# A change to a kernel

A Trainium2 kernel in raw Bass for eight cores. Each change is traced through the code before it is run; then its result is given, and at the end why.

## The inputs

From the reference program:

~~~python
kernel_name = 'mk_xattn_seq_d2_seqx_r8_c4b142'
~~~

The reference program's inputs, by name, type and shape, before any split over the cores:

~~~text
x: float32 [16, 256, 128]
ctx_768: float32 [16, 64, 96]
L0_xattn_pre_w1: float32 [96, 128]
L0_xattn_pre_w2: float32 [128, 128]
L0_xattn_norm_w: float32 [4, 128]
L0_xattn_in_proj_w: float32 [4, 512, 128]
L0_xattn_conv_w: float32 [4, 256, 4]
L0_xattn_conv_b: float32 [4, 256]
L0_xattn_x_proj_w: float32 [4, 40, 256]
L0_xattn_dt_proj_w: float32 [4, 256, 8]
L0_xattn_dt_proj_b: float32 [4, 256]
L0_xattn_A_log: float32 [4, 256, 16]
L0_xattn_D_param: float32 [4, 256]
L0_xattn_out_proj_w: float32 [4, 128, 256]
L0_xattn_final_norm_w: float32 [128]
L1_xattn_Wq1: float32 [128, 1024]
L1_xattn_Wk1: float32 [128, 1024]
L1_xattn_Wv1: float32 [128, 1024]
L1_xattn_Wo1: float32 [1024, 128]
L1_xattn_bo1: float32 [128]
L1_xattn_Wq2: float32 [128, 1024]
L1_xattn_Wk2: float32 [96, 1024]
L1_xattn_Wv2: float32 [96, 1024]
L1_xattn_Wo2: float32 [1024, 128]
L1_xattn_bo2: float32 [128]
L1_xattn_Wp: float32 [128, 1024]
L1_xattn_bp: float32 [1024]
L1_xattn_Wf: float32 [512, 128]
L1_xattn_bf: float32 [128]
L1_xattn_g1: float32 [128]
L1_xattn_b1: float32 [128]
L1_xattn_g2: float32 [128]
L1_xattn_b2: float32 [128]
L1_xattn_g3: float32 [128]
L1_xattn_b3: float32 [128]
~~~

## The kernel

This version passes the check below. Parts that the changes do not touch are left out, as marked.

~~~python
import concourse.bass as bass
from concourse import mybir
from contextlib import ExitStack
fp32 = mybir.dt.float32
ALU = mybir.AluOpType
ACT = mybir.ActivationFunctionType
AX = mybir.AxisListType
CORES = 8
P = 128
B = 16 // CORES
S = 256
SC = 64
T = S + SC
CD = 96
L = 4
DI = 256
NH = DI // P
NS = 16
DC = 4
DR = 8
EPS = 1e-5
BANK = 512
SIZES = [3, 3, 3, 3, 3, 1]
NG = len(SIZES)
STARTS = [sum(SIZES[:g]) for g in range(NG)]
PIECES = [(h, STARTS[g], n) for h in range(NH) for g, n in enumerate(SIZES)]
NP = len(PIECES)
STEPS = L * B
RING = 6
HRING = 8
PRING = 2
POOL_PIECES = (2, 4, 10)
DVE_PIECES = tuple(i for i in range(NP) if i not in POOL_PIECES)
NPOOL, NDVE = len(POOL_PIECES), len(DVE_PIECES)
BC = 2 * NS
XPW = BC + DR
DTROW = BC
U_RMS, U_XI, U_XP, U_Z, U_DT = 0, 1, 3, (4, 5), 6
NU = 8
CH_NORM, CH_BIAS, CH_D, NCH = 0, 1, 1 + NH, 1 + 2 * NH
def mamba_phase(nc, H, X, XN, vec, eye, ones, ctxT, dram):
    ctx = ExitStack()
    with ctx:
        def sb(name, shape, dt=fp32):
            return ctx.enter_context(nc.sbuf_tensor(name, shape, dt))
        def sem(name):
            return ctx.enter_context(nc.semaphore(name))
        eps, nil = sb("eps", [P, 1]), sb("nil", [P, max(SIZES), 1])
        ip = sb("ip", [P, L, 2 * DI])
        cw = sb("cw", [P, L, DC, DI])
        Wxp = sb("Wxp", [P, L, NH, XPW])
        Wdt = sb("Wdt", [P, L, DI])
        Wop = sb("Wop", [P, L, NH, P])
        ch = sb("ch", [P, L, NCH])
        A = sb("A", [P, L * NH * NS])
        dg = sb("dg", [P, 2, NH, P])
        sq = sb("sq", [P, T])
        rs = sb("rs", [P, T])
        xn = sb("xn", [P, T + DC - 1])
        F = sb("F", [P, T])
        u = sb("u", [P, 2, NH, T])
        sz = sb("sz", [P, 2, NH, T])
        dt = sb("dt", [P, 2, NH, T])
        dtu = sb("dtu", [P, 2, NH, T])
        Bb = sb("Bb", [P, NS, T])
        Cb = sb("Cb", [P, 2, NS, T])
        dA = sb("dA", [P, RING, max(SIZES), T])
        dB = sb("dB", [P, PRING, max(SIZES), T])
        hs = sb("hs", [P, HRING, max(SIZES), T])
        yg = sb("yg", [P, NH, T])
        w1, w2, pre = hs[0:CD, HRING - 1, 0, 0:P], hs[:, HRING - 1, 1, 0:P], hs[:, HRING - 1, 2, 0:B * SC]
        psB = [ctx.enter_context(nc.psum_tensor(f"psB{i}", [P, 2 * BANK], fp32)) for i in range(2)]
        psY = ctx.enter_context(nc.psum_tensor("psY", [P, BANK], fp32))
        psV = ctx.enter_context(nc.psum_tensor("psV", [P, BANK], fp32))
        psP = [ctx.enter_context(nc.psum_tensor(f"psP{i}", [P, BANK], fp32)) for i in range(2)]
        pre_in, x_in, small_in, eye_in = sem("pre_in"), sem("x_in"), sem("small_in"), sem("eye_in")
        front_in = [sem(f"front_in{l}") for l in range(L)]
        proj_in = [sem(f"proj_in{l}") for l in range(L)]
        later_in = sem("later_in")
        rows_stored = sem("rows_stored")
        b_in = [sem(f"b_in{g}") for g in range(NG)]
        c_in = [[sem(f"c_in{par}_{g}") for g in range(NG)] for par in range(2)]
        consts_set, zero_set, idle_set = sem("consts_set"), sem("zero_set"), sem("idle_set")
        pre_mm, pre_act = sem("pre_mm"), sem("pre_act")
        folded, a_exp, a_ready = sem("folded"), sem("a_exp"), sem("a_ready")
        h_updated, sq_ready, rstd_ready, xn_ready = sem("h_updated"), sem("sq_ready"), sem("rstd_ready"), sem("xn_ready")
        proj_done, proj_evac = sem("proj_done"), sem("proj_evac")
        dtu_ready, v_ready = sem("dtu_ready"), sem("v_ready")
        drive_done, pdrive_done = sem("drive_done"), sem("pdrive_done")
        dA_ready, pdA_ready, scan_done = sem("dA_ready"), sem("pdA_ready"), sem("scan_done")
        dg_set, z_done, reduce_done, g_ready = sem("dg_set"), sem("z_done"), sem("reduce_done"), sem("g_ready")
        out_done = sem("out_done")
        fin_sq, fin_sum, fin_ln, fin_rs = sem("fin_sq"), sem("fin_sum"), sem("fin_ln"), sem("fin_rs")
        fin_x, fin_xc, fin_scaled = sem("fin_x"), sem("fin_xc"), sem("fin_scaled")
        block = ctx.enter_context(nc.Block())
        def first_needed(U):
            return SC if U // B == L - 1 else 0
        def seq(U):
            return H[:, U % B, :]
        def drives(U, i):
            return U * NDVE + DVE_PIECES.index(i) + 1
        def pdrives(U, i):
            return U * NPOOL + POOL_PIECES.index(i) + 1
        def flat(t, n):
            return t[:, 0:n * T].rearrange("p (n t) -> p n t", t=T)
        fb = (STEPS - 2) % B
        fsq, frs, fxc, fsum = sq[:, 0:S], rs[:, 0:S], xn[:, 0:S], psP[1][:, 0:S]
        @block.sync
        def _(sp):
            for dst, src in ((w1, dram["pre_w1"]), (ctxT[:], dram["ctxT"]), (w2, dram["pre_w2"])):
                sp.dma_start(dst, src).then_inc(pre_in, 16)
            sp.dma_start(H[:, :, SC:T], dram["xT"]).then_inc(x_in, 16)
            for dst, src in ((ones[:], dram["ones"]), (ch[:], dram["ch"]), (A[:], dram["al"])):
                sp.dma_start(dst, src).then_inc(small_in, 16)
            def front_weights(l):
                for dst, src in ((ip[:, l], dram["ip"][l]), (cw[:, l], dram["cw"](l))):
                    sp.dma_start(dst, src).then_inc(front_in[l], 16)
            def proj_weights(l):
                for dst, src in ((Wxp[:, l], dram["xp"][l]), (Wdt[DTROW:DTROW + DR + 1, l], dram["dtw"][l]),
                                 (Wop[:, l], dram["op"][l])):
                    sp.dma_start(dst, src).then_inc(proj_in[l], 16)
            def spread(f):
                t0 = first_needed(f)
                sp.wait_ge(proj_evac, f * NU + U_XP + 1)
                sp.dma_start(dram["bc"][f], F[0:BC, :]).then_inc(rows_stored, 16)
                sp.wait_ge(rows_stored, 16 * (f + 1))
                def b_rows(g):
                    n0, n = STARTS[g], SIZES[g]
                    if f >= 1:
                        if NG + g in POOL_PIECES:
                            sp.wait_ge(pdrive_done, pdrives(f - 1, NG + g))
                        else:
                            sp.wait_ge(drive_done, drives(f - 1, NG + g))
                    sp.dma_start(Bb[:, n0:n0 + n, :],
                                 dram["bc"][f:f + 1, n0:n0 + n, :].broadcast_to([P, n, T])).then_inc(b_in[g], 16)
                def c_rows(g):
                    n0, n = STARTS[g], SIZES[g]
                    if f >= 2:
                        sp.wait_ge(z_done, (f - 2) * NP + NG + g + 1)
                    sp.dma_start(Cb[:, f % 2, n0:n0 + n, t0:],
                                 dram["bc"][f:f + 1, NS + n0:NS + n0 + n, t0:].broadcast_to([P, n, T - t0])
                                 ).then_inc(c_in[f % 2][g], 16)
                for g in range(4):
                    b_rows(g)
                c_rows(0)
                b_rows(4)
                b_rows(5)
                for g in range(1, NG):
                    c_rows(g)
            front_weights(0)
            proj_weights(0)
            sp.dma_start(eye[:], dram["eye"]).then_inc(eye_in, 16)
            front_weights(1)
            front_weights(2)
            for f in range(STEPS):
                spread(f)
                if f + 1 < L:
                    if f + 1 > 2:
                        front_weights(f + 1)
                    proj_weights(f + 1)
                elif f + 1 == L:
                    for dst, src in dram["later"]:
                        sp.dma_start(dst, src).then_inc(later_in, 16)
            sp.wait_ge(later_in, 16 * len(dram["later"]))
        @block.gpsimd
        def _(pool):
            nc.gpsimd.memset(eps[:], EPS)
            nc.gpsimd.memset(nil[:], 0.0)
            nc.gpsimd.memset(xn[:, 0:DC - 1], 0.0).then_inc(consts_set, 1)
            def times_u(f, h):
                pool.wait_ge(proj_evac, f * NU + U_DT + h + 1)
                if f >= 2:
                    pool.wait_ge(v_ready, (f - 2) * NH + h + 1)
                nc.gpsimd.tensor_tensor(dtu[:, f % 2, h], dt[:, f % 2, h], u[:, f % 2, h],
                                        ALU.mult).then_inc(dtu_ready, 1)
            def drive(U, i):
                h, n0, n = PIECES[i]
                k = pdrives(U, i) - 1
                pool.wait_ge(b_in[i % NG], 16 * (U + 1))
                pool.wait_ge(dtu_ready, U * NH + h + 1)
                if k >= PRING:
                    before = (k - PRING) // NPOOL * NP + POOL_PIECES[(k - PRING) % NPOOL]
                    pool.wait_ge(scan_done, before + 1)
                nc.gpsimd.tensor_tensor(dB[:, k % PRING, 0:n], Bb[:, n0:n0 + n, :],
                                        dtu[:, U % 2, h:h + 1, :].broadcast_to([P, n, T]),
                                        ALU.mult).then_inc(pdrive_done, 1)
            def times_c(U, i):
                h, n0, n = PIECES[i]
                t0 = first_needed(U)
                if h == 0:
                    pool.wait_ge(c_in[U % 2][i], 16 * (U // 2 + 1))
                pool.wait_ge(scan_done, U * NP + i + 1)
                r = (U * NP + i) % HRING
                nc.gpsimd.tensor_tensor(hs[:, r, 0:n, t0:], hs[:, r, 0:n, t0:], Cb[:, U % 2, n0:n0 + n, t0:],
                                        ALU.mult).then_inc(z_done, 1)
            def fold(l):
                pool.wait_ge(front_in[l], 16 * 2)
                nc.gpsimd.tensor_tensor(cw[:, l], ip[:, l, 0:DI].unsqueeze(1).broadcast_to([P, DC, DI]), cw[:, l],
                                        ALU.mult).then_inc(folded, 1)
            def skip_weights(l):
                if l >= 2:
                    pool.wait_ge(reduce_done, (l - 1) * B * NP)
                nc.gpsimd.tensor_tensor(dg[:, l % 2], eye[:].unsqueeze(1).broadcast_to([P, NH, P]),
                                        ch[:, l, CH_D:CH_D + NH].unsqueeze(2).broadcast_to([P, NH, P]),
                                        ALU.mult).then_inc(dg_set, 1)
            pool.wait_ge(folded, 1)
            fold(1)
            for h in range(NH):
                times_u(0, h)
            fold(2)
            pool.wait_ge(small_in, 16 * 3)
            pool.wait_ge(eye_in, 16)
            skip_weights(0)
            skip_weights(1)
            for U in range(STEPS):
                f = U + 1
                drive(U, 2)
                if U > 0:
                    times_u(U, 1)
                times_c(U, 0)
                drive(U, 4)
                for i in range(1, 7):
                    times_c(U, i)
                if U % B == 0 and 2 <= U // B + 1 < L:
                    if U // B + 1 > 2:
                        fold(U // B + 1)
                    skip_weights(U // B + 1)
                times_c(U, 7)
                drive(U, 10)
                if f < STEPS:
                    times_u(f, 0)
                times_c(U, 8)
                times_c(U, 9)
                times_c(U, 10)
                times_c(U, 11)
        @block.scalar
        def _(act):
            act.wait_ge(pre_mm, 1)
            nc.scalar.activation(pre, psP[0][:, 0:B * SC], ACT.Silu).then_inc(pre_act, 1)
            act.wait_ge(pre_mm, 2)
            nc.scalar.activation(H[:, :, 0:SC], psP[1][:, 0:B * SC].rearrange("p (b t) -> p b t", t=SC),
                                 ACT.Copy).then_inc(pre_act, 1)
            nc.scalar.preload_act_table_set("natural_log_exp_and_others")
            act.wait_ge(consts_set, 1)
            act.wait_ge(small_in, 16 * 3)
            nc.scalar.activation(A[:], A[:], ACT.Exp).then_inc(a_exp, 1)
            act.wait_ge(a_exp, 1)
            nc.scalar.activation(A[:], A[:], ACT.Copy, scale=-1.0).then_inc(a_ready, 1)
            def evac(f, q, out, func=ACT.Identity, t0=0, **kw):
                act.wait_ge(proj_done, f * NU + q + 1)
                nc.scalar.activation(out, psP[q % 2][:out.shape[0], t0:T], func, **kw).then_inc(proj_evac, 1)
            def square(f):
                if f < B:
                    act.wait_ge(x_in, 16)
                    act.wait_ge(pre_act, 2)
                    nc.scalar.activation(sq[:], seq(f), ACT.Square).then_inc(sq_ready, 1)
                else:
                    act.wait_ge(out_done, f - B + 1)
                    nc.scalar.activation(sq[:], psP[1][:, 0:T], ACT.Square).then_inc(sq_ready, 1)
            def residual(U):
                t0 = first_needed(U)
                act.wait_ge(out_done, U + 1)
                nc.scalar.activation(seq(U)[:, t0:], psP[1][:, t0:T], ACT.Copy).then_inc(h_updated, 1)
            def rstd(f):
                evac(f, U_RMS, rs[:], ACT.Ln, scale=1.0 / P, bias=eps[:])
                act.wait_ge(proj_evac, f * NU + U_RMS + 1)
                nc.scalar.activation(psP[U_RMS][:, 0:T], rs[:], ACT.Exp, scale=-0.5).then_inc(rstd_ready, 1)
            def front_out(f):
                par, l, t0 = f % 2, f // B, first_needed(f)
                nc.scalar.preload_act_table_set("silu_and_others")
                if f >= 2:
                    act.wait_ge(g_ready, (f - 1) * NH)
                for h in range(NH):
                    evac(f, U_XI + h, u[:, par, h, :], ACT.Silu, bias=ch[:, l, CH_BIAS + h:CH_BIAS + h + 1])
                if f >= 1:
                    act.wait_ge(rows_stored, 16 * f)
                evac(f, U_XP, F[0:XPW, :])
                for h in range(NH):
                    evac(f, U_Z[h], sz[:, par, h, t0:], ACT.Silu, t0)
                nc.scalar.preload_act_table_set("softplus")
                if f >= 2:
                    act.wait_ge(dtu_ready, (f - 1) * NH)
                    act.wait_ge(dA_ready, (f - 1) * NDVE)
                    act.wait_ge(pdA_ready, (f - 1) * NPOOL)
                for h in range(NH):
                    evac(f, U_DT + h, dt[:, par, h], ACT.Softplus)
                nc.scalar.preload_act_table_set("natural_log_exp_and_others")
            def drive_input(U, h):
                act.wait_ge(dtu_ready, U * NH + h + 1)
                if U > 0 or h > 0:
                    act.wait_ge(drive_done, drives(U, NG - 1) if h else drives(U - 1, NP - 1))
                nc.scalar.activation(psV[:, 0:T], dtu[:, U % 2, h], ACT.Copy).then_inc(v_ready, 1)
            def decay(U, i):
                h, n0, n = PIECES[i]
                l = U // B
                act.wait_ge(proj_evac, U * NU + U_DT + h + 1)
                if i in POOL_PIECES:
                    act.wait_ge(scan_done, U * NP + i - 1)
                    dst, ready = flat(psB[i % 2], n), pdA_ready
                    nc.scalar.activation(dst[:, :, 0:1], nil[:, 0:n], ACT.Copy)
                else:
                    k = drives(U, i) - 1
                    if k >= RING:
                        before = (k - RING) // NDVE * NP + DVE_PIECES[(k - RING) % NDVE]
                        act.wait_ge(scan_done, before + 1)
                    dst, ready = dA[:, k % RING, 0:n], dA_ready
                for m in range(n):
                    a = (l * NH + h) * NS + n0 + m
                    last = nc.scalar.activation(dst[:, m, 1:T], dt[:, U % 2, h, 1:T], ACT.Exp, scale=A[:, a:a + 1])
                last.then_inc(ready, 1)
            def fin_square(j):
                if j == 0:
                    act.wait_ge(h_updated, STEPS - 1)
                else:
                    act.wait_ge(fin_xc, 1)
                nc.scalar.activation(fsq, fxc if j else H[:, fb, SC:T], ACT.Square).then_inc(fin_sq, 1)
            def fin_deviation(j):
                act.wait_ge(fin_sum, (1, 3)[j])
                nc.scalar.activation(frs, fsum, ACT.Ln, bias=eps[:], scale=1.0 / P).then_inc(fin_ln, 1)
                act.wait_ge(fin_ln, j + 1)
                nc.scalar.activation(frs, frs, ACT.Exp, scale=-0.5).then_inc(fin_rs, 1)
            act.wait_ge(a_ready, 1)
            square(0)
            rstd(0)
            front_out(0)
            decay(0, 0)
            drive_input(0, 0)
            decay(0, 1)
            for U in range(STEPS):
                f = U + 1
                for i in (3, 5, 6, 2, 7, 8, 9):
                    decay(U, i)
                if f < STEPS:
                    square(f)
                    if U > 0:
                        residual(U - 1)
                    rstd(f)
                decay(U, 4)
                drive_input(U, 1)
                if f < STEPS:
                    front_out(f)
                else:
                    residual(U - 1)
                    fin_square(0)
                    fin_deviation(0)
                    fin_square(1)
                    fin_deviation(1)
                decay(U, 10)
                decay(U, 11)
# ... lines 350 to 355 left out
        def _(dve):
# ... lines 357 to 360 left out
            def normalise(f):
                dve.wait_ge(rstd_ready, f + 1)
                if f >= B:
                    dve.wait_ge(h_updated, f - B + 1)
                l = f // B
                nc.vector.scalar_tensor_tensor(xn[:, DC - 1:], seq(f), ch[:, l, CH_NORM:CH_NORM + 1], psP[U_RMS][:, 0:T],
                                               ALU.mult, ALU.mult).then_inc(xn_ready, 1)
            def gate(U, h):
                t0 = first_needed(U)
                dve.wait_ge(reduce_done, U * NP + (h + 1) * NG)
                nc.vector.tensor_tensor(yg[:, h, t0:], sz[:, U % 2, h, t0:], psY[:, t0:T], ALU.mult).then_inc(g_ready, 1)
            def drive(U, i):
                h, n0, n = PIECES[i]
                dve.wait_ge(b_in[i % NG], 16 * (U + 1))
                dve.wait_ge(v_ready, U * NH + h + 1)
                if U * NP + i >= 2:
                    dve.wait_ge(scan_done, U * NP + i - 1)
                nc.vector.tensor_tensor(flat(psB[i % 2], n), Bb[:, n0:n0 + n, :],
                                        psV[:, 0:T].unsqueeze(1).broadcast_to([P, n, T]),
                                        ALU.mult).then_inc(drive_done, 1)
# ... lines 381 to 388 left out
                    dve.wait_ge(pdA_ready, k + 1)
                    drive = dB[:, k % PRING, 0:n].rearrange("p n t -> p (n t)")
                else:
                    k = drives(U, i) - 1
                    dve.wait_ge(drive_done, k + 1)
                    dve.wait_ge(dA_ready, k + 1)
                    decays = dA[:, k % RING, 0:n].rearrange("p n t -> p (n t)")
                nc.vector.tensor_tensor_scan(hs[:, (U * NP + i) % HRING, 0:n].rearrange("p n t -> p (n t)"),
                                             decays, drive, 0.0, ALU.mult, ALU.add).then_inc(scan_done, 1)
            def fin_norm():
                dve.wait_ge(later_in, 16 * len(dram["later"]))
                dve.wait_ge(fin_rs, 1)
                nc.vector.scalar_tensor_tensor(X[:, fb], H[:, fb, SC:T], vec[:, V_FN:V_FN + 1], frs, ALU.mult,
                                               ALU.mult).then_inc(fin_x, 1)
            def fin_centre():
                dve.wait_ge(fin_sum, 2)
                nc.vector.scalar_tensor_tensor(fxc, fsum, -1.0 / P, X[:, fb], ALU.mult, ALU.add).then_inc(fin_xc, 1)
            def fin_scale():
                dve.wait_ge(fin_rs, 2)
                nc.vector.scalar_tensor_tensor(fxc, fxc, vec[:, V_G:V_G + 1], frs, ALU.mult,
                                               ALU.mult).then_inc(fin_scaled, 1)
                dve.wait_ge(fin_scaled, 1)
                nc.vector.tensor_scalar(XN[:, fb], fxc, vec[:, V_B:V_B + 1], None, ALU.add)
            dve.wait_ge(small_in, 16 * 3)
            dve.wait_ge(front_in[0], 16 * 2)
            nc.vector.tensor_tensor(cw[:, 0], ip[:, 0, 0:DI].unsqueeze(1).broadcast_to([P, DC, DI]), cw[:, 0],
                                    ALU.mult).then_inc(folded, 1)
            dve.wait_ge(consts_set, 1)
            normalise(0)
            drive(0, 0)
            scan(0, 0)
            drive(0, 1)
            for U in range(STEPS):
                f = U + 1
                if U > 0:
                    scan(U, 0)
                scan(U, 1)
                if U > 0:
                    gate(U - 1, 1)
                drive(U, 3)
                scan(U, 2)
                scan(U, 3)
                if f < STEPS:
                    normalise(f)
                drive(U, 5)
                scan(U, 4)
                if f == STEPS:
# ... lines 436 to 453 left out
                if f < STEPS:
                    drive(f, 0)
                    drive(f, 1)
            gate(STEPS - 1, 1)
        @block.tensor
        def _(pe):
            def keep_warm(n):
                data = hs[:, 0, 0:2].rearrange("p n t -> p (n t)")
                for _ in range(n):
                    nc.tensor.matmul(psB[1][:, 0:BANK], data[:, 0:P], data[:, 0:BANK], start=True, stop=True)
            def keep_busy(n):
                for _ in range(n):
                    nc.tensor.matmul(psP[0][:], ones[:], ip[:, 0, :], start=True, stop=True)
            pe.wait_ge(idle_set, 1)
            keep_warm(2)
            pe.wait_ge(pre_in, 16 * 3)
            nc.tensor.matmul(psP[0][:, 0:B * SC], w1, ctxT[:], start=True, stop=True).then_inc(pre_mm, 1)
            pe.wait_ge(pre_act, 1)
            nc.tensor.matmul(psP[1][:, 0:B * SC], w2, pre, start=True, stop=True).then_inc(pre_mm, 1)
            keep_warm(2)
            pe.wait_ge(pre_act, 2)
            pe.wait_ge(consts_set, 1)
            pe.wait_ge(zero_set, 1)
            pe.wait_ge(small_in, 16 * 3)
            def use(f, q):
                if f * NU + q >= 2:
                    pe.wait_ge(proj_evac, f * NU + max(q - 1, 0))
                return psP[q % 2]
            def rms(f):
                bank = use(f, U_RMS)
                pe.wait_ge(sq_ready, f + 1)
                nc.tensor.matmul(bank[:, 0:T], ones[:], sq[:], start=True, stop=True).then_inc(proj_done, 1)
            def in_x(f, h):
                bank = use(f, U_XI + h)
                pe.wait_ge(xn_ready, f + 1)
                pe.wait_ge(folded, f // B + 1)
                for t in range(DC):
                    last = nc.tensor.matmul(bank[:, 0:T], cw[:, f // B, t, h * P:(h + 1) * P], xn[:, t:t + T],
                                            start=(t == 0), stop=(t == DC - 1))
                last.then_inc(proj_done, 1)
            def in_z(f, h):
                t0 = first_needed(f)
                bank = use(f, U_Z[h])
                nc.tensor.matmul(bank[:, t0:T], ip[:, f // B, DI + h * P:DI + (h + 1) * P], xn[:, DC - 1 + t0:],
                                 start=True, stop=True).then_inc(proj_done, 1)
            def x_proj(f):
                bank = use(f, U_XP)
                pe.wait_ge(proj_evac, f * NU + U_XI + NH)
                pe.wait_ge(proj_in[f // B], 16 * 3)
                for h in range(NH):
                    last = nc.tensor.matmul(bank[0:XPW, 0:T], Wxp[:, f // B, h, :], u[:, f % 2, h, :],
                                            start=(h == 0), stop=(h == NH - 1))
                last.then_inc(proj_done, 1)
            def dt_proj(f, h):
                bank = use(f, U_DT + h)
                pe.wait_ge(proj_evac, f * NU + U_XP + 1)
                rows = slice(DTROW, DTROW + DR + 1)
                nc.tensor.matmul(bank[:, 0:T], Wdt[rows, f // B, h * P:(h + 1) * P], F[rows, :],
                                 start=True, stop=True).then_inc(proj_done, 1)
            def reduce(U, i):
                h, n0, n = PIECES[i]
                t0 = first_needed(U)
                if n0 == 0:
                    if U > 0 or h > 0:
                        pe.wait_ge(g_ready, U * NH + h)
                    pe.wait_ge(dg_set, U // B + 1)
                    nc.tensor.matmul(psY[:, t0:T], dg[:, U // B % 2, h, :], u[:, U % 2, h, t0:], start=True, stop=False)
# ... lines 521 to 525 left out
            def out_proj(U, h):
                t0 = first_needed(U)
                if h == 0:
                    pe.wait_ge(proj_evac, min(U + 2, STEPS) * NU)
                    if U == STEPS - 1:
                        pe.wait_ge(fin_ln, 2)
                    nc.tensor.matmul(psP[1][:, t0:T], eye[:], seq(U)[:, t0:], start=True, stop=False)
                pe.wait_ge(g_ready, U * NH + h + 1)
                last = nc.tensor.matmul(psP[1][:, t0:T], Wop[:, U // B, h, :], yg[:, h, t0:],
                                        start=False, stop=(h == NH - 1))
                if h == NH - 1:
                    last.then_inc(out_done, 1)
            def fin_sums(j):
                if j == 0:
                    pe.wait_ge(h_updated, STEPS - 1)
                if j == 1:
                    pe.wait_ge(fin_x, 1)
                else:
                    pe.wait_ge(fin_sq, 1 + j // 2)
                nc.tensor.matmul(fsum, ones[:], X[:, fb] if j == 1 else fsq, start=True, stop=True).then_inc(fin_sum, 1)
            rms(0)
            keep_warm(2)
# ... lines 548 to 553 left out
            dt_proj(0, 1)
            pe.wait_ge(eye_in, 16)
            for U in range(STEPS):
                f = U + 1
# ... lines 558 to 588 left out
HEADS = 16
DH = 64
INNER = HEADS * DH
PAIRS = HEADS // 2
QT = S // P
FFI = 4 * P
FC = FFI // P
TOK = B * S
QSCALE = DH ** -0.5
V_FN, V_G, V_B, V_BO, V_BF, V_BP, NVEC = 0, 1, 4, 7, 9, 10, 18
NQKV = 12
RINGP = 4
HALF = PAIRS // 2
CG = 2 * QT
def attention_phase(nc, H, X, XN, eye, ones, ctxT, vec, wq, wk, wv, wo, load, ca, ff, out):
    ctx = ExitStack()
    with ctx:
        def sb(name, shape):
            return ctx.enter_context(nc.sbuf_tensor(name, shape, fp32))
        def sem(name):
            return ctx.enter_context(nc.semaphore("at_" + name))
        def bank(name):
            return ctx.enter_context(nc.psum_tensor("at_" + name, [P, BANK], fp32))
# ... lines 612 to 621 left out
        oT = sb("oT", [P, 2, PAIRS, S])
        kT, vT = sb("kT", [P, PAIRS, B * SC]), sb("vT", [P, PAIRS, B * SC])
        G = sb("G", [P, B, PAIRS, 2, SC])
        VW = sb("VW", [P, B, PAIRS, P])
        cmax = sb("cmax", [P, CG, HEADS // 2])
        csum, cinv = sb("csum", [P, CG, HEADS // 2]), sb("cinv", [P, CG, HEADS // 2])
        cp = sb("cp", [P, CG, HEADS // 2, SC])
        cpT = sb("cpT", [P, 2, HALF, S])
        gl, m = sb("gl", [P, B, FC, S]), sb("m", [P, B, FC, S])
# ... lines 631 to 650 left out
        NJ = B * PAIRS
        NH2 = B * HEADS
        NC = B * CG
        def ln(which, b):
            return which * B + b - 1
        def cunit(n):
            return n // CG, n % CG // QT, n % QT
        def gate_bank(b, two):
            return bO[two] if b == 0 else (bR, bW)[two]
        @block.sync
        def _(sp):
            for dst, src in load[0]:
                sp.dma_start(dst, src).then_inc(ca_in, 16)
            for dst, src in load[1]:
                sp.dma_start(dst, src).then_inc(ff_in, 16)
            for b in range(B):
                sp.wait_ge(y_done, b + 1)
                sp.dma_start(out[:, b * S:(b + 1) * S], y[:, b]).then_inc(stored, 16)
            sp.wait_ge(ca_in, 16 * len(load[0]))
            sp.wait_ge(ff_in, 16 * len(load[1]))
            sp.wait_ge(stored, 16 * B)
        @block.gpsimd
        def _(pool):
            nc.gpsimd.memset(eps[:], EPS).then_inc(eps_set, 1)
            nc.gpsimd.tensor_tensor(hsq[:], H[:, 1, SC:T], H[:, 1, SC:T], ALU.mult).then_inc(h_sq, 1)
            def normalise(h):
                pool.wait_ge(rinv_done, h + 1)
                r = h % RINGP
                nc.gpsimd.tensor_tensor(pr[:, r], pr[:, r], rinv[:, :, h % HEADS:h % HEADS + 1].broadcast_to([P, QT, S]),
                                        ALU.mult).then_inc(norm_done, 1)
            def cnormalise(n):
                pool.wait_ge(cinv_done, n + 1)
                t = cp[:, n % CG]
                nc.gpsimd.tensor_tensor(t, t, cinv[:, n % CG, :].unsqueeze(2).broadcast_to([P, HEADS // 2, SC]),
                                        ALU.mult).then_inc(cnorm_done, 1)
            for h in range(NH2):
                normalise(h)
            for n in range(NC):
                cnormalise(n)
        @block.tensor
        def _(pe):
            def rms():
                pe.wait_ge(h_sq, 1)
                nc.tensor.matmul(bS[1][:, 0:S], ones[:], hsq[:], start=True, stop=True).then_inc(h_sum, 1)
            def mean(which, b):
                if which == 0:
                    pe.wait_ge(x_ready, b)
                    dst = bT[b]
                else:
                    pe.wait_ge(wo_evac if which == 1 else co_evac, b + 1)
                    dst = bR
                nc.tensor.matmul(dst[:, 0:S], ones[:], X[:, b], start=True, stop=True).then_inc(mean_sum, 1)
            def variance(which, b):
                pe.wait_ge(sq_ready, ln(which, b) + 1)
                dst = bO[b] if which == 0 else bR
                nc.tensor.matmul(dst[:, 0:S], ones[:], xsq[:, b], start=True, stop=True).then_inc(var_sum, 1)
            def proj_bank(b, n):
                return bW if b == 0 and n % 2 else bR
# ... lines 709 to 729 left out
            def scores(h):
                b, p2, lo = h // HEADS, h % HEADS // 2, h % 2 * DH
                if h >= 2:
                    pe.wait_ge(exp_done, h - 1)
                if h % HEADS == 0:
                    pe.wait_ge(q_evac, b * 4 + 4)
                    pe.wait_ge(kv_evac, b * 8 + 8)
                for t in range(QT):
                    last = nc.tensor.matmul(bS[h % 2][:, t * S:(t + 1) * S], q[lo:lo + DH, b % 2, p2, t * P:(t + 1) * P],
                                            k[lo:lo + DH, b % 2, p2, :], start=True, stop=True)
                last.then_inc(s_done, 1)
            def transposes(h):
                if h >= 2:
                    pe.wait_ge(t_evac, h - 1)
                pe.wait_ge(norm_done, h + 1)
                for kt in range(QT):
                    for t in range(QT):
                        last = nc.tensor.transpose(bT[h % 2][:, kt * S + t * P:kt * S + (t + 1) * P],
                                                   pr[:, h % RINGP, t, kt * P:(kt + 1) * P], eye[:])
                last.then_inc(t_done, 1)
# ... lines 750 to 760 left out
            def output(b):
                pe.wait_ge(o_evac, (b + 1) * PAIRS)
                for p2 in range(PAIRS):
                    last = nc.tensor.matmul(bW[:, 0:S], wo[:, p2, :], oT[:, b % 2, p2, :],
                                            start=(p2 == 0), stop=(p2 == PAIRS - 1))
                last.then_inc(wo_done, 1)
            def context_kv(w, part, dst):
                for i in range(HALF):
                    c = (part * HALF + i) * P
                    last = nc.tensor.matmul(dst[:, i * B * SC:(i + 1) * B * SC], w[:, c:c + P], ctxT[:],
                                            start=True, stop=True)
                last.then_inc(ctx_done, 1)
            def context_g(part):
                for i in range(HALF):
                    for e, dst in enumerate((bR, bW)):
                        lo, p2 = e * DH, part * HALF + i
                        last = nc.tensor.matmul(dst[:, i * B * SC:(i + 1) * B * SC], wq2[lo:lo + DH, p2, :],
                                                kT[lo:lo + DH, p2, :], start=True, stop=True)
                last.then_inc(ctx_done, 1)
            def context_vw(r):
# ... lines 781 to 787 left out
                for i in range(HALF):
                    for e in range(2):
                        lo, p2 = e * DH, part * HALF + i
                        last = nc.tensor.matmul(bO[e][lo:lo + DH, i * P:(i + 1) * P], vT[lo:lo + DH, p2, b * SC:(b + 1) * SC],
                                                wo2[lo:lo + DH, p2, :], start=True, stop=True)
                last.then_inc(ctx_done, 1)
# ... lines 794 to 805 left out
            def ctransposes(n):
                if n < 2:
                    pe.wait_ge(t_evac, NH2)
                else:
                    pe.wait_ge(ct_evac, n - 1)
                pe.wait_ge(cnorm_done, n + 1)
                for i in range(HALF):
                    last = nc.tensor.transpose(bT[n % 2][:, i * P:(i + 1) * P],
                                               cp[:, n % CG, 2 * i:2 * i + 2, :].rearrange("p e s -> p (e s)"), eye[:])
                last.then_inc(ct_done, 1)
# ... lines 816 to 828 left out
            def chunks(b, two, dst, first):
                for e in range(2):
                    lo = first + (2 * two + e) * P
                    last = nc.tensor.matmul(dst[:, e * S:(e + 1) * S], wp[:, lo:lo + P], XN[:, b], start=True, stop=True)
                return last
            def gate(b, two):
                if two == 0:
                    pe.wait_ge(xn_ready, ln(2, b) + 1)
                    if b == 0:
                        pe.wait_ge(ctx_act, 10)
                        pe.wait_ge(ctx_dve, 6)
                elif b > 0:
                    pe.wait_ge(co_evac, B)
                chunks(b, two, gate_bank(b, two), FFI).then_inc(g_done, 1)
            def value(b, two):
                if b == 0:
                    pe.wait_ge(csub_done, NC)
                else:
                    pe.wait_ge(m_done, (b - 1) * FC + 2 * two + 2)
                chunks(b, two, bS[two], 0).then_inc(a_done, 1)
            def feed(b):
                if b == 0:
                    pe.wait_ge(ct_evac, NC)
                for c in range(FC):
                    pe.wait_ge(m_done, b * FC + c + 1)
                    last = nc.tensor.matmul(bT[b][:, 0:S], wf[:, c, :], m[:, b, c, :], start=(c == 0), stop=(c == FC - 1))
                last.then_inc(f_done, 1)
# ... lines 856 to 943 left out
        def _(act):
            act.wait_ge(eps_set, 1)
            def rsqrt_mean(i, r, src, summed, logged, ready):
                act.wait_ge(summed, i + 1)
                nc.scalar.activation(r, src[:, 0:S], ACT.Ln, bias=eps[:], scale=1.0 / P).then_inc(logged, 1)
                act.wait_ge(logged, i + 1)
                nc.scalar.activation(r, r, ACT.Exp, scale=-0.5).then_inc(ready, 1)
            def square(which, b):
                act.wait_ge(xc_ready, ln(which, b) + 1)
                nc.scalar.activation(xsq[:, b], xc[:, b], ACT.Square).then_inc(sq_ready, 1)
            def deviation(which, b):
                rsqrt_mean(ln(which, b), rs[:, b], bO[b] if which == 0 else bR, var_sum, ln_done, rs_ready)
            def q_out(b, n):
                act.wait_ge(proj_done, b * NQKV + n + 1)
                src = bW if b == 0 and n % 2 else bR
                nc.scalar.activation(q[:, b % 2, 2 * n:2 * n + 2, :].rearrange("p a s -> p (a s)"), src[:],
                                     ACT.Copy, scale=QSCALE).then_inc(q_evac, 1)
            def probabilities(h):
                act.wait_ge(max_done, h + 1)
                if h >= RINGP:
                    act.wait_ge(t_done, h - RINGP + 1)
                for t in range(QT):
                    last = nc.scalar.activation(pr[:, h % RINGP, t, :], bS[h % 2][:, t * S:(t + 1) * S], ACT.Exp,
                                                bias=nmax[:, h % HEADS, t:t + 1],
                                                accum_out=rsum[:, t, h % HEADS:h % HEADS + 1])
                last.then_inc(exp_done, 1)
            def heads_out(J):
                act.wait_ge(av_done, J + 1)
                nc.scalar.activation(oT[:, J // PAIRS % 2, J % PAIRS, :], bO[J % 2][:, 0:S], ACT.Copy).then_inc(o_evac, 1)
            def keys_out(part):
                act.wait_ge(ctx_done, part + 1)
                nc.scalar.activation(kT[:, part * HALF:(part + 1) * HALF].rearrange("p a s -> p (a s)"),
                                     (bR, bW)[part][:], ACT.Copy, scale=QSCALE).then_inc(ctx_act, 1)
            def g_out(part):
                act.wait_ge(ctx_done, 5 + part)
                for e, src in enumerate((bR, bW)):
                    nc.scalar.activation(G[:, :, part * HALF:(part + 1) * HALF, e, :].rearrange("p b a s -> p a b s"),
                                         src[:].rearrange("p (a b s) -> p a b s", b=B, s=SC), ACT.Copy).then_inc(ctx_act, 1)
            def vw_out(r):
                act.wait_ge(ctx_done, 7 + r)
                nc.scalar.activation(VW[0:DH, r // 2, r % 2 * HALF:(r % 2 + 1) * HALF, :].rearrange("p a d -> p (a d)"),
                                     bO[0][0:DH, :], ACT.Copy).then_inc(ctx_act, 1)
            def cexponentials(n):
                act.wait_ge(csub_done, n + 1)
                t = cp[:, n % CG].rearrange("p h s -> p (h s)")
                nc.scalar.activation(t, t, ACT.Exp).then_inc(cexp_done, 1)
            def cprobs_out(n):
                b, part, t = cunit(n)
                act.wait_ge(ct_done, n + 1)
                if 2 * b + part >= 2:
                    act.wait_ge(co_half, 2 * b + part - 1)
                nc.scalar.activation(cpT[:, (2 * b + part) % 2, :, t * P:(t + 1) * P],
                                     bT[n % 2][:].rearrange("p (a s) -> p a s", s=P), ACT.Copy).then_inc(ct_evac, 1)
            def gelu(b):
                for c in range(FC):
                    act.wait_ge(g_done, b * FC // 2 + c // 2 + 1)
                    nc.scalar.activation(gl[:, b, c, :], gate_bank(b, c // 2)[:, c % 2 * S:(c % 2 + 1) * S], ACT.Gelu,
                                         bias=vec[:, V_BP + FC + c:V_BP + FC + c + 1]).then_inc(gelu_done, 1)
# ... lines 1002 to 1056 left out
        def _(dve):
            def rmsnorm(b):
                dve.wait_ge(h_rs, b)
                nc.vector.scalar_tensor_tensor(X[:, b], H[:, b, SC:T], vec[:, V_FN:V_FN + 1], hrs[:],
                                               ALU.mult, ALU.mult).then_inc(x_ready, 1)
            def centre(which, b):
                dve.wait_ge(mean_sum, ln(which, b) + 1)
                src = bT[b] if which == 0 else bR
                nc.vector.scalar_tensor_tensor(xc[:, b], src[:, 0:S], -1.0 / P, X[:, b],
                                               ALU.mult, ALU.add).then_inc(xc_ready, 1)
            def scale_shift(which, b):
                i = ln(which, b)
                dve.wait_ge(rs_ready, i + 1)
                nc.vector.scalar_tensor_tensor(xc[:, b], xc[:, b], vec[:, V_G + which:V_G + which + 1], rs[:, b],
                                               ALU.mult, ALU.mult).then_inc(scaled, 1)
                dve.wait_ge(scaled, i + 1)
                nc.vector.tensor_scalar(XN[:, b], xc[:, b], vec[:, V_B + which:V_B + which + 1], None,
                                        ALU.add).then_inc(xn_ready, 1)
            def kv_out(b, n):
                dve.wait_ge(proj_done, b * NQKV + 4 + n + 1)
                if n < 4:
                    dst = k[:, b % 2, 2 * n:2 * n + 2, :].rearrange("p a s -> p (a s)")
                else:
                    dst = v[:, b % 2, (n - 4) // 2, n % 2 * BANK:(n % 2 + 1) * BANK]
                src = bW if b == 0 and n % 2 else bR
                nc.vector.tensor_copy(dst, src[:]).then_inc(kv_evac, 1)
            def maximum(h):
                dve.wait_ge(s_done, h + 1)
                nc.vector.tensor_reduce(nmax[:, h % HEADS, :], bS[h % 2][:].rearrange("p (t s) -> p t s", s=S), axis=AX.X,
                                        op=ALU.max, negate=True).then_inc(max_done, 1)
            def inverse(h):
                dve.wait_ge(exp_done, h + 1)
                c = slice(h % HEADS, h % HEADS + 1)
                nc.vector.reciprocal(rinv[:, :, c], rsum[:, :, c]).then_inc(rinv_done, 1)
            def probs_out(h):
                dve.wait_ge(t_done, h + 1)
                if h >= RINGP:
                    dve.wait_ge(av_done, h // 2 - 1)
                nc.vector.tensor_copy(prT[:, h % RINGP].rearrange("p a s -> p (a s)"), bT[h % 2][:]).then_inc(t_evac, 1)
            def residual(b, done, count, bias, added):
                dve.wait_ge(done, count)
                nc.vector.scalar_tensor_tensor(X[:, b], bW[:, 0:S], vec[:, bias:bias + 1], X[:, b],
                                               ALU.add, ALU.add).then_inc(added, 1)
            def values_out(part):
                dve.wait_ge(ctx_done, 3 + part)
                nc.vector.tensor_copy(vT[:, part * HALF:(part + 1) * HALF].rearrange("p a s -> p (a s)"),
                                      (bR, bW)[part][:]).then_inc(ctx_dve, 1)
            def vw_out(r):
                dve.wait_ge(ctx_done, 7 + r)
                nc.vector.tensor_copy(VW[DH:P, r // 2, r % 2 * HALF:(r % 2 + 1) * HALF, :].rearrange("p a d -> p (a d)"),
                                      bO[1][DH:P, :]).then_inc(ctx_dve, 1)
            def subtract_max(n):
                s = bS[n % 2][:].rearrange("p (h s) -> p h s", s=SC)
                dve.wait_ge(cs_done, n + 1)
                nc.vector.tensor_reduce(cmax[:, n % CG, :], s, axis=AX.X, op=ALU.max).then_inc(cmax_done, 1)
                dve.wait_ge(cmax_done, n + 1)
                if n >= CG:
                    dve.wait_ge(ct_done, n - CG + 1)
                nc.vector.tensor_tensor(cp[:, n % CG], s, cmax[:, n % CG, :].unsqueeze(2).broadcast_to([P, HEADS // 2, SC]),
                                        ALU.subtract).then_inc(csub_done, 1)
            def sums(n):
                dve.wait_ge(cexp_done, n + 1)
                nc.vector.tensor_reduce(csum[:, n % CG, :], cp[:, n % CG], axis=AX.X, op=ALU.add).then_inc(csum_done, 1)
                dve.wait_ge(csum_done, n + 1)
                nc.vector.reciprocal(cinv[:, n % CG, :], csum[:, n % CG, :]).then_inc(cinv_done, 1)
            def gated(b):
                for c in range(FC):
                    dve.wait_ge(a_done, b * FC // 2 + c // 2 + 1)
                    dve.wait_ge(gelu_done, b * FC + c + 1)
                    nc.vector.scalar_tensor_tensor(m[:, b, c, :], bS[c // 2][:, c % 2 * S:(c % 2 + 1) * S],
                                                   vec[:, V_BP + c:V_BP + c + 1], gl[:, b, c, :],
                                                   ALU.add, ALU.mult).then_inc(m_done, 1)
            def finish(b):
                dve.wait_ge(f_done, b + 1)
                nc.vector.scalar_tensor_tensor(y[:, b], bT[b][:, 0:S], vec[:, V_BF:V_BF + 1], X[:, b],
                                               ALU.add, ALU.add).then_inc(y_done, 1)
# ... lines 1133 to 1192 left out
def build(nc, ins, out):
    ctx = ExitStack()
    with ctx:
        def sb(name, shape):
            return ctx.enter_context(nc.sbuf_tensor(name, shape, fp32))
        eye = sb("eye", [P, P])
        ones = sb("ones", [P, P])
        ctxT = sb("ctxT", [CD, B * SC])
        vec = sb("vec", [P, NVEC])
        H = sb("H", [P, B, T])
        X, XN = (sb(n, [P, B, S]) for n in ("X", "XN"))
# ... lines 1204 to 1207 left out
        def taps(l):
            s = ins["cw"][l:l + 1].rearrange("a k e -> a (k e)").broadcast_to([P, DC * DI])
            return s.rearrange("p (k e) -> p k e", e=DI)
        bc = nc.dram_tensor("bc_rows", (STEPS, 2 * NS, T), fp32).ap()
        dram = dict({k: ins[k] for k in ("eye", "ones", "ctxT", "pre_w1", "pre_w2", "xT", "ip", "xp", "dtw",
                                         "op", "al", "ch")}, cw=taps, later=later, bc=bc)
        mamba_phase(nc, H, X, XN, vec, eye, ones, ctxT, dram)
        wq2, wo2 = (sb(n, [P, PAIRS, P]) for n in ("wq2", "wo2"))
        wk2, wv2 = (sb(n, [CD, INNER]) for n in ("wk2", "wv2"))
        wp = sb("wp", [P, 2 * FFI])
        wf = sb("wf", [P, FC, P])
        load = ([(wk2[:], ins["wk2"]), (wv2[:], ins["wv2"]), (wq2[:], ins["wq2"]), (wo2[:], ins["wo2"])],
                [(wp[:], ins["wp"]), (wf[:], ins["wf"])])
        attention_phase(nc, H, X, XN, eye, ones, ctxT, vec, wq1, wk1, wv1, wo1, load, (wq2, wk2, wv2, wo2), (wp, wf), out)
def kernel(**inputs):
    import numpy as np
# ... lines 1224 to 1234 left out
    every = dict(
        ones=np.ones((P, P), np.float32), eye=np.eye(P, dtype=np.float32),
        pre_w1=m["pre_w1"], pre_w2=m["pre_w2"],
        ip=m["in_proj_w"].transpose(0, 2, 1),
        cw=m["conv_w"].transpose(0, 2, 1),
        xp=halves(xp), op=halves(m["out_proj_w"]),
        dtw=np.concatenate([m["dt_proj_w"].transpose(0, 2, 1), m["dt_proj_b"][:, None, :]], axis=1),
        al=m["A_log"].reshape(L, NH, P, NS).transpose(2, 0, 1, 3).reshape(P, L * NH * NS),
        ch=np.concatenate([m["norm_w"][:, :, None], chan(m["conv_b"]), chan(m["D_param"])], axis=2).transpose(1, 0, 2),
        vec=np.concatenate([col(v) for v in (m["final_norm_w"], t["g1"], t["g2"], t["g3"], t["b1"], t["b2"], t["b3"],
                                             t["bo1"], t["bo2"], t["bf"], t["bp"])], axis=1),
# ... lines 1246 to 1250 left out
    for c in range(CORES):
        own = slice(c * B, (c + 1) * B)
        arrays = dict(every, ctxT=np.ascontiguousarray(a["ctx_768"][own].reshape(B * SC, CD).T),
                      xT=np.ascontiguousarray(a["x"][own].transpose(2, 0, 1)))
        in_maps.append({f"in_{k}": v for k, v in arrays.items()})
    nc = bacc.Bacc("TRN2", target_bir_lowering=False, num_devices=1)
    ins = {k: nc.dram_tensor(f"in_{k}", v.shape, mybir.dt.from_np(v.dtype), kind="ExternalInput").ap()
           for k, v in arrays.items()}
    out = nc.dram_tensor("out_0", (P, TOK), fp32, kind="ExternalOutput").ap()
# ... lines 1260 to 1264 left out
~~~

## The check

Each version is built for the chip and then run in the instruction-level simulator with its race detector on. The run must end, and the outputs must be finite and agree with the reference within bounds. A version can fail by a data race, a semaphore race, a deadlock, NaN or inf, wrong values, a read of memory that it has not written, or a refusal by the build. The simulator fills memory that was never written with NaN and refuses most reads of bytes that still belong to an earlier tile.

## Change 1, to the kernel above

~~~diff
--- before.py
+++ after.py
@@ -73,7 +73,9 @@
         psY = ctx.enter_context(nc.psum_tensor("psY", [P, BANK], fp32))
         psV = ctx.enter_context(nc.psum_tensor("psV", [P, BANK], fp32))
         psP = [ctx.enter_context(nc.psum_tensor(f"psP{i}", [P, BANK], fp32)) for i in range(2)]
-        pre_in, x_in, small_in, eye_in = sem("pre_in"), sem("x_in"), sem("small_in"), sem("eye_in")
+        pre_in, small_in, eye_in = sem("pre_in"), sem("small_in"), sem("eye_in")
+        x_in = [sem(f"x_in{b}") for b in range(B)]
+        a_in, z_in = sem("a_in"), sem("z_in")
         front_in = [sem(f"front_in{l}") for l in range(L)]
         proj_in = [sem(f"proj_in{l}") for l in range(L)]
         later_in = sem("later_in")
@@ -109,9 +111,12 @@
         def _(sp):
             for dst, src in ((w1, dram["pre_w1"]), (ctxT[:], dram["ctxT"]), (w2, dram["pre_w2"])):
                 sp.dma_start(dst, src).then_inc(pre_in, 16)
-            sp.dma_start(H[:, :, SC:T], dram["xT"]).then_inc(x_in, 16)
-            for dst, src in ((ones[:], dram["ones"]), (ch[:], dram["ch"]), (A[:], dram["al"])):
+            sp.dma_start(H[:, 0, SC:T], dram["xT"][:, 0]).then_inc(x_in[0], 16)
+            for dst, src in ((ones[:], dram["ones"]), (ch[:], dram["ch"])):
                 sp.dma_start(dst, src).then_inc(small_in, 16)
+            sp.dma_start(ip[:, 0, 0:DI], dram["ip"][0][:, 0:DI]).then_inc(front_in[0], 16)
+            sp.dma_start(cw[:, 0], dram["cw"](0)).then_inc(front_in[0], 16)
+            sp.dma_start(ip[:, 0, DI:], dram["ip"][0][:, DI:]).then_inc(z_in, 16)
             def front_weights(l):
                 for dst, src in ((ip[:, l], dram["ip"][l]), (cw[:, l], dram["cw"](l))):
                     sp.dma_start(dst, src).then_inc(front_in[l], 16)
@@ -147,8 +152,9 @@
                 b_rows(5)
                 for g in range(1, NG):
                     c_rows(g)
-            front_weights(0)
             proj_weights(0)
+            sp.dma_start(A[:], dram["al"]).then_inc(a_in, 16)
+            sp.dma_start(H[:, 1, SC:T], dram["xT"][:, 1]).then_inc(x_in[1], 16)
             sp.dma_start(eye[:], dram["eye"]).then_inc(eye_in, 16)
             front_weights(1)
             front_weights(2)
@@ -208,7 +214,7 @@
             for h in range(NH):
                 times_u(0, h)
             fold(2)
-            pool.wait_ge(small_in, 16 * 3)
+            pool.wait_ge(small_in, 16 * 2)
             pool.wait_ge(eye_in, 16)
             skip_weights(0)
             skip_weights(1)
@@ -237,21 +243,18 @@
         def _(act):
             act.wait_ge(pre_mm, 1)
             nc.scalar.activation(pre, psP[0][:, 0:B * SC], ACT.Silu).then_inc(pre_act, 1)
-            act.wait_ge(pre_mm, 2)
-            nc.scalar.activation(H[:, :, 0:SC], psP[1][:, 0:B * SC].rearrange("p (b t) -> p b t", t=SC),
-                                 ACT.Copy).then_inc(pre_act, 1)
             nc.scalar.preload_act_table_set("natural_log_exp_and_others")
-            act.wait_ge(consts_set, 1)
-            act.wait_ge(small_in, 16 * 3)
-            nc.scalar.activation(A[:], A[:], ACT.Exp).then_inc(a_exp, 1)
-            act.wait_ge(a_exp, 1)
-            nc.scalar.activation(A[:], A[:], ACT.Copy, scale=-1.0).then_inc(a_ready, 1)
+            def decay_rates():
+                act.wait_ge(a_in, 16)
+                nc.scalar.activation(A[:], A[:], ACT.Exp).then_inc(a_exp, 1)
+                act.wait_ge(a_exp, 1)
+                nc.scalar.activation(A[:], A[:], ACT.Copy, scale=-1.0).then_inc(a_ready, 1)
             def evac(f, q, out, func=ACT.Identity, t0=0, **kw):
                 act.wait_ge(proj_done, f * NU + q + 1)
                 nc.scalar.activation(out, psP[q % 2][:out.shape[0], t0:T], func, **kw).then_inc(proj_evac, 1)
             def square(f):
                 if f < B:
-                    act.wait_ge(x_in, 16)
+                    act.wait_ge(x_in[f], 16)
                     act.wait_ge(pre_act, 2)
                     nc.scalar.activation(sq[:], seq(f), ACT.Square).then_inc(sq_ready, 1)
                 else:
@@ -319,10 +322,12 @@
                 nc.scalar.activation(frs, fsum, ACT.Ln, bias=eps[:], scale=1.0 / P).then_inc(fin_ln, 1)
                 act.wait_ge(fin_ln, j + 1)
                 nc.scalar.activation(frs, frs, ACT.Exp, scale=-0.5).then_inc(fin_rs, 1)
-            act.wait_ge(a_ready, 1)
+            act.wait_ge(consts_set, 1)
             square(0)
             rstd(0)
             front_out(0)
+            decay_rates()
+            act.wait_ge(a_ready, 1)
             decay(0, 0)
             drive_input(0, 0)
             decay(0, 1)
@@ -409,7 +414,10 @@
                                                ALU.mult).then_inc(fin_scaled, 1)
                 dve.wait_ge(fin_scaled, 1)
                 nc.vector.tensor_scalar(XN[:, fb], fxc, vec[:, V_B:V_B + 1], None, ALU.add)
-            dve.wait_ge(small_in, 16 * 3)
+            dve.wait_ge(pre_mm, 2)
+            nc.vector.tensor_copy(H[:, :, 0:SC], psP[1][:, 0:B * SC].rearrange("p (b t) -> p b t", t=SC)
+                                  ).then_inc(pre_act, 1)
+            dve.wait_ge(small_in, 16 * 2)
             dve.wait_ge(front_in[0], 16 * 2)
             nc.vector.tensor_tensor(cw[:, 0], ip[:, 0, 0:DI].unsqueeze(1).broadcast_to([P, DC, DI]), cw[:, 0],
                                     ALU.mult).then_inc(folded, 1)
@@ -474,7 +482,7 @@
             pe.wait_ge(pre_act, 2)
             pe.wait_ge(consts_set, 1)
             pe.wait_ge(zero_set, 1)
-            pe.wait_ge(small_in, 16 * 3)
+            pe.wait_ge(small_in, 16 * 2)
             def use(f, q):
                 if f * NU + q >= 2:
                     pe.wait_ge(proj_evac, f * NU + max(q - 1, 0))
@@ -494,6 +502,8 @@
             def in_z(f, h):
                 t0 = first_needed(f)
                 bank = use(f, U_Z[h])
+                if f == 0:
+                    pe.wait_ge(z_in, 16)
                 nc.tensor.matmul(bank[:, t0:T], ip[:, f // B, DI + h * P:DI + (h + 1) * P], xn[:, DC - 1 + t0:],
                                  start=True, stop=True).then_inc(proj_done, 1)
             def x_proj(f):
~~~

### Trace

**Step 1. The hunks in order.**
- Semaphores: `x_in` becomes a list of B = 2; `a_in` and `z_in` are new.
- Sync start: `H[:, 0, SC:T]` goes on `x_in[0]`. `ones` and `ch` go on `small_in`. `ip[:, 0, 0:DI]` and `cw[:, 0]` go on `front_in[0]`. `ip[:, 0, DI:]` goes on `z_in`.
- Sync later: `front_weights(0)` is gone. `A` goes on `a_in` and `H[:, 1, SC:T]` on `x_in[1]`, both after `proj_weights(0)`.
- Pool, vector and tensor: the `small_in` waits drop from 48 to 32.
- Scalar: the copy of `psP[1]` into `H[:, :, 0:SC]` is gone. `decay_rates` collects the work on `A` and runs after `front_out(0)`. `square(f)` waits for `x_in[f]`.
- Vector: a `tensor_copy` from `psP[1]` into `H[:, :, 0:SC]` now increments `pre_act`.
- Tensor: `in_z(0, h)` waits for `z_in`.

**Step 2. DMA shapes and counts.**
`dram["xT"][:, 0]` is [128, 256], and `H[:, 0, 64:320]` is [128, 256]. `dram["ip"][0]` is [128, 512], so its halves are [128, 256] each, matching `ip[:, 0, 0:256]` and `ip[:, 0, 256:]`. `dram["cw"](0)` is [128, 4, 256], as is `cw[:, 0]`.

Counts: `small_in` gets 2 × 16 = 32, and its three printed waits ask for 32. `front_in[0]` gets 32, and the vector waits for `16 * 2`. `z_in`, `a_in` and each `x_in[b]` get 16. Each wait asks for the whole total of its semaphore; by the Trainium skill's DMA page, partial counts of DMAs in flight together do not tell which bytes have landed. No printed wait still asks for 48. Three more semaphores are few beside the 256 on the core, of which some are reserved.

**Step 3. Does the new vector wait close a cycle?**
The vector waits for `pre_mm` 2. The tensor engine gives that after `idle_set`, `pre_in` 48 and `pre_act` 1. The scalar engine gives `pre_act` 1 after `pre_mm` 1, which comes from the first tensor matmul that increments `pre_mm`. Nothing in this chain needs a vector instruction behind the new wait.

`idle_set` and `zero_set` are incremented on lines left out. No printed vector line from the new copy through `drive(0, 1)` increments either. The passing code needed `zero_set` before `rms(0)`, hence before `normalise(0)`. An increment on the vector would therefore stand before the new wait, on lines 357 to 360. The chain is acyclic as far as it is printed.

**Step 4. `pre_act` now has two incrementing engines.**
Could the wait for 1 be met by the vector? The copy is issued after `dve.wait_ge(pre_mm, 2)`, and the second matmul follows `pe.wait_ge(pre_act, 1)`. So the scalar increment is always first and the vector increment second. `pe.wait_ge(pre_act, 2)` and the one in `square` need both. There is no ambiguity.

**Step 5. Legality and banks of the copy.**
The source is `psP[1][:, 0:128]` viewed as [128, 2, 64] fp32; the destination is `H[:, :, 0:64]`. The Trainium skill's PSUM page lets VectorE read PSUM, and the output is in SBUF. Does another engine touch the `psP[1]` bank meanwhile? `keep_warm(2)` writes `psB[1]`, another tensor of whole banks. `rms(0)` writes `psP[0]`. The first later writer of `psP[1]` is `in_x(0, 0)`, after the tensor engine's `pre_act` 2. No collision arises.

**Step 6. Readers of `H`.**
Scalar `square(0)` reads `H[:, 0, :]` after `x_in[0]` 16 and `pre_act` 2, so both parts have landed. `normalise(0)` on the vector reads bytes written earlier on the same engine. A pipeline flush alone does not make that safe, but `dve.wait_ge(rstd_ready, 1)` does: it follows `square(0)`, which waited for the copy's increment.

For f = 1, `square(1)` waits for `x_in[1]`, and `normalise(1)` waits for `rstd_ready` 2. `out_proj(0, 0)` reads `seq(0)` after `proj_evac` 16, long after both squares. For f ≥ 2, `square` reads `psP[1]`, and `normalise(2)` waits for `h_updated` 1. The DMA to `H[:, 1, 64:320]` touches neither `H[:, 0, :]` nor the copied columns 0 to 63.

**Step 7. `ch`, `ones` and `eps` on the scalar engine.**
The scalar engine no longer waits for `small_in`, yet `front_out(0)` uses `ch` as bias. Each such `evac` waits for `proj_done`. The tensor engine increments it after `pe.wait_ge(small_in, 16 * 2)`, so `ch` has landed by a transitive order. `ones` is read by `rms` behind that same wait. `eps` and `nil` are covered by `act.wait_ge(consts_set, 1)`, now directly before `square(0)`. The vector has its own 32 before reading `ch` in `normalise`. Pool has its own before `skip_weights`.

**Step 8. `A`.**
`decay_rates` waits for `a_in` 16, takes Exp, waits for `a_exp` 1, negates, and `a_ready` 1 is awaited before `decay(0, 0)`. All readers of `A` are `decay` calls on this engine. Both in-place steps have a wait between them. The table at that place is the one preloaded at the end of `front_out(0)`, which holds exp. The sync queue reaches the `A` load without any wait, so nothing hangs.

**Step 9. The second half of `ip[:, 0]`.**
Formerly `folded` 1 implied the whole of `ip[:, 0]`; now it implies only columns 0 to 255. The fold reads `ip[:, 0, 0:DI]`, which is covered. `in_z(0, 0)` waits for `z_in` before its matmul, and later calls of layer 0 follow it on the tensor queue.

Another reader remains: `keep_busy` streams `ip[:, 0, :]`, all 512 columns. Is it called before `in_z(0, 0)`? No call is printed. Between `keep_warm(2)` and `dt_proj(0, 1)` exactly six lines are left out, 548 to 553. `proj_done` is a running count by q, so `in_x` twice, `x_proj`, `in_z` twice and `dt_proj(0, 0)` must come there in order. Written singly, or with two-line loops for the pairs, they take six lines. That leaves no room for `keep_busy`, whose calls would then lie in lines 558 to 588, behind the `z_in` wait. This is an inference about unseen lines, so some doubt remains.

**Step 10. Other engines beside the moved code.**
Pool waits for `folded` 1 and `front_in[1]`, and both are unaffected. `x_proj(0)` still waits for `proj_in[0]` 48. The buffer `pre` in `hs` slot 7 is written by the scalar engine and read by the second matmul, ordered by `pre_act` 1 as before. `eye` is loaded later in the queue but keeps its `eye_in` waits.

**Step 11. Weighing.**
No fault was found in the printed lines. The riskiest new access is the read of `ip[:, 0, DI:]` now that `folded` no longer covers it; `pe.wait_ge(z_in, 16)` in `in_z` closes it. An early `keep_busy` would be a data race, but the line count speaks against one. The moved copy into `H` is closed by `pre_act` 2. The forecast is that the version passes.

Verdict before the run: it passes the check (chance of passing: 87 in 100).

### Result

The version passed the check. It also gave the right result on a Trainium2 chip.

## Why change 1 passed

A near version failed with a semaphore race:

~~~text
SemaphoreRace: Activation (I-691) waits for semaphore $101 x_in >= 16, which can be met by SP (I-55) (incremented it to 16) and also by SP (I-65) (incremented it to 32): on hardware the wait may pass after either.
~~~

From that version to this one:

~~~diff
--- before.py
+++ after.py
@@ -74,5 +74,6 @@
         psV = ctx.enter_context(nc.psum_tensor("psV", [P, BANK], fp32))
         psP = [ctx.enter_context(nc.psum_tensor(f"psP{i}", [P, BANK], fp32)) for i in range(2)]
-        pre_in, x_in, small_in, eye_in = sem("pre_in"), sem("x_in"), sem("small_in"), sem("eye_in")
+        pre_in, small_in, eye_in = sem("pre_in"), sem("small_in"), sem("eye_in")
+        x_in = [sem(f"x_in{b}") for b in range(B)]
         a_in, z_in = sem("a_in"), sem("z_in")
         front_in = [sem(f"front_in{l}") for l in range(L)]
@@ -111,5 +112,5 @@
             for dst, src in ((w1, dram["pre_w1"]), (ctxT[:], dram["ctxT"]), (w2, dram["pre_w2"])):
                 sp.dma_start(dst, src).then_inc(pre_in, 16)
-            sp.dma_start(H[:, 0, SC:T], dram["xT"][:, 0]).then_inc(x_in, 16)
+            sp.dma_start(H[:, 0, SC:T], dram["xT"][:, 0]).then_inc(x_in[0], 16)
             for dst, src in ((ones[:], dram["ones"]), (ch[:], dram["ch"])):
                 sp.dma_start(dst, src).then_inc(small_in, 16)
@@ -154,5 +155,5 @@
             proj_weights(0)
             sp.dma_start(A[:], dram["al"]).then_inc(a_in, 16)
-            sp.dma_start(H[:, 1, SC:T], dram["xT"][:, 1]).then_inc(x_in, 16)
+            sp.dma_start(H[:, 1, SC:T], dram["xT"][:, 1]).then_inc(x_in[1], 16)
             sp.dma_start(eye[:], dram["eye"]).then_inc(eye_in, 16)
             front_weights(1)
@@ -254,5 +255,5 @@
             def square(f):
                 if f < B:
-                    act.wait_ge(x_in, 16 * (f + 1))
+                    act.wait_ge(x_in[f], 16)
                     act.wait_ge(pre_act, 2)
                     nc.scalar.activation(sq[:], seq(f), ACT.Square).then_inc(sq_ready, 1)
~~~

The version holds because each half of `H` has its own semaphore. The place most easily broken is `square(0)`, which reads `H[:, 0, :]` while the load of `H[:, 1, SC:T]` may still be in flight. The sync queue issues both loads with no wait between them. With `act.wait_ge(x_in[f], 16)`, only the load of row f can meet the wait, and 16 is its whole count.

The near version put both loads on one `x_in` and waited for `16 * (f + 1)`, so `square(0)` waited for 16 out of 32. The message says that SP (I-55) or SP (I-65) can meet that wait. Ten sync DMAs lie from the first `H` load to the second (`ones`, `ch`, three loads of `ip` and `cw`, three of `proj_weights`, `A`, then `H[:, 1]`), matching 65 − 55. No other printed line of the near version increments `x_in`, so the two are these loads, and I-691, which waits for 16, is the wait in `square(0)`.

The deciding rule is in the message and in the Trainium skill's DMA page: two DMAs in flight on one semaphore can fill a count before the earlier has fully landed. The kernel before the change loaded both rows with one DMA, so its `act.wait_ge(x_in, 16)` was unambiguous. On a chip the near version could read stale `H` (not run).

The trace in hindsight. The forecast was right. Step 2 decided it: "`a_in` and each `x_in[b]` get 16. Each wait asks for the whole total of its semaphore". Step 6 then ordered the readers of `H`. Step 11, however, ranked `ip[:, 0, DI:]` as riskiest and did not name the split load of `H`, which one shared `x_in` would have broken.

Step 2 is false where it says "No printed wait still asks for 48": `pe.wait_ge(pre_in, 16 * 3)` and `pe.wait_ge(proj_in[f // B], 16 * 3)` do; the words hold for `small_in` only.

Steps 3 and 9 rested on left-out lines. The result settles both for this program: no deadlock arose over `idle_set` or `zero_set`, and the detector found no race on `ip[:, 0, DI:]`. It does not show where `keep_busy` is called.

To carry over. When one load is split into several DMAs that may be in flight together, check that a wait for an earlier part does not use a partial count of a semaphore they share; give each part its own semaphore, or wait for the full total.
